# A change to a kernel

A Trainium2 kernel in Tile for eight cores. Each change is traced through the code before it is run; then its result is given, and at the end why.

## The inputs

From the reference program:

~~~python
kernel_name = 'mk_hybrid_d1_jaxref_r8_c20243'
~~~

The reference program's inputs, by name, type and shape, before any split over the cores:

~~~text
L0_attn_a_x: bfloat16 [4, 512, 256]
L0_attn_a_w_qkv: bfloat16 [256, 768]
L0_attn_a_w_out: bfloat16 [256, 256]
L0_attn_a_ln_scale: bfloat16 [16]
L0_attn_a_ln_bias: bfloat16 [16]
L0_attn_b_Wq: bfloat16 [256, 256]
L0_attn_b_Wk: bfloat16 [256, 256]
L0_attn_b_Wv: bfloat16 [256, 256]
L0_attn_b_Wo: bfloat16 [256, 256]
L0_ffn_router_w: bfloat16 [32, 256]
L0_ffn_expert_bias: bfloat16 [32]
L0_ffn_gate_w: bfloat16 [32, 128, 256]
L0_ffn_up_w: bfloat16 [32, 128, 256]
L0_ffn_down_w: bfloat16 [32, 256, 128]
L0_ffn_shared_gate_w: bfloat16 [128, 256]
L0_ffn_shared_up_w: bfloat16 [128, 256]
L0_ffn_shared_down_w: bfloat16 [256, 128]
~~~

## The kernel

This version passes the check below. Lines that stand in the diff are not repeated here, as marked.

~~~python
import numpy as np
import ml_dtypes
import concourse.bass as bass
from concourse import mybir
F32 = mybir.dt.float32
F32R = mybir.dt.float32r
BF = mybir.dt.bfloat16
F16 = mybir.dt.float16
ALU = mybir.AluOpType
AF = mybir.ActivationFunctionType
AX = mybir.AxisListType
LAG = 6
WARM = 8
SHIFT = 42.0
def input_shard_spec():
    return {"L0_attn_a_x": (("core_a", "core_b"), None, None)}
def _tables():
    t = {}
    inv = 1.0 / 10000.0 ** (np.arange(0, 16, 2, dtype=np.float64) / 16)
    dd = np.arange(128) % 16
    def table(tok):
        ang = inv[dd % 8][:, None] * tok[None, :]
        return np.concatenate([np.cos(ang), np.sin(ang) * np.where(dd < 8, 1.0, -1.0)[:, None]], 1).astype(np.float32)
    tok = np.zeros(512)
    r = np.arange(64)
    for kt in range(4):
        tok[kt * 128:kt * 128 + 64] = 2 * (64 * kt + r)
        tok[kt * 128 + 64:kt * 128 + 128] = 2 * (64 * kt + r) + 1
    t["csk"] = table(tok)
    q = np.zeros((2, 128, 576), np.float32)
    for c in range(2):
        q[c, :, :512] = table(2.0 * np.arange(256) + c)
        p = np.arange(128)[:, None]
        i = np.arange(64)[None, :]
        q[c, :, 512:] = np.where(p < 64, p <= i, (p - 64) <= i - 1 + c)
    t["csq"] = q
    blk = np.kron(np.eye(8), np.ones((16, 16)))
    C = np.eye(128) - blk / 16
    P = np.zeros((128, 128))
    for r_ in range(128):
        P[r_, r_ ^ 8] = 1
    con = np.zeros((128, 640), np.float32)
    con[:, 0:128] = C.T
    con[:, 128:256] = (C @ P).T
    con[:, 256:384] = blk / 16
    con[:, 384:512] = np.eye(128)
    for m in range(128):
        con[32 * (m // 32) + 16, 512 + m] = 1
    t["con"] = con
    cb = np.zeros((128, 512 + 128 + 512 + 256 + 1), np.float32)
    cb[:, 0:128] = np.eye(128)
    cb[:, 128:256] = np.eye(128) - 1.0 / 256
    cb[:, 256:384] = -1.0 / 256
    cb[:, 384:512] = 1.0
    o = 640
    for half in range(2):
        for s in range(4):
            for d in range(16):
                cb[64 * half + 16 * s + d, o + 256 * half + 32 * s + d] = 1
                cb[64 * half + 16 * s + d, o + 256 * half + 128 + 32 * s + 16 + d] = 1
    o = 1152
    for half in range(2):
        for s in range(4):
            for d in range(16):
                cb[64 * half + 16 * s + d, o + 128 * half + 32 * s + d] = 1
                cb[64 * half + 16 * s + d, o + 128 * half + 32 * s + 16 + d] = 1
    cb[:, 1408] = -((np.arange(128) % 32) >= 16).astype(np.float32)
    t["cb"] = cb.astype(ml_dtypes.bfloat16)
    rep = np.zeros((16, 128), np.float32)
    for m in range(128):
        rep[m % 16, m] = 1
    t["rep"] = rep.astype(ml_dtypes.bfloat16)
    return t
def kernel(tc, ins, outs):
    nc = tc.nc
    T = _tables()
    D = {k: nc.inline_tensor(v, name="c_" + k) for k, v in T.items()}
# ... lines 78 to 95 stand in the diff
    pd_cm, pdt = phase("pd")
    p2_cm, p2 = phase("p2")
    pa_cm, pa = phase("pa")
    cb = sb.tile([128, 512], BF, name="cb")
    A.dma_start(out=cb[:], in_=D["cb"][:, 0:512])
    wqkv = pa.tile([128, 2, 768], BF, name="wqkv")
    A.dma_start(out=wqkv[:], in_=ins["L0_attn_a_w_qkv"][:, :].rearrange("(c p) n -> p c n", p=128))
    A.preload_act_table_set(EXPSET)
    xk = pa.tile([128, 4, 256], BF, name="xk")
    xv = x[0].rearrange("(k r two) d -> two r k d", r=64, two=2)
    SY.dma_start(out=xk[0:64], in_=xv[0])
    SY.dma_start(out=xk[64:128], in_=xv[1])
    xo = sb.tile([128, 2, 256], BF, name="xo")
    xov = x[0].rearrange("(t p two) d -> two p t d", p=128, two=2)
    csk = pa.tile([128, 1024], F32, name="csk")
    SY.dma_start(out=csk[:], in_=D["csk"][:, :])
    SY.dma_start(out=xo[:], in_=xov[bass.ds(c, 1)].rearrange("o r k d -> (o r) k d"))
    con = sb.tile([128, 640], F32, name="con")
    SY.dma_start(out=con[:], in_=D["con"][:, :])
    csq = sb.tile([128, 576], F32, name="csq")
    SY.dma_start(out=csq[:], in_=D["csq"][bass.ds(c, 1)].rearrange("o p n -> (o p) n"))
    mk = csq[:, 512:576]
    cbs = sb.tile([128, 897], BF, name="cbs")
    SY.dma_start(out=cbs[:], in_=D["cb"][:, 512:1409])
    rep = sb.tile([16, 128], BF, name="rep")
    SY.dma_start(out=rep[:], in_=D["rep"][:, :])
    lnsb = sb.tile([16, 2], BF, name="lnsb")
    SY.dma_start(out=lnsb[:, 0:1], in_=ins["L0_attn_a_ln_scale"][:].rearrange("(p o) -> p o", o=1))
    SY.dma_start(out=lnsb[:, 1:2], in_=ins["L0_attn_a_ln_bias"][:].rearrange("(p o) -> p o", o=1))
    ebias = sb.tile([128, 32], BF, name="ebias")
    woA = pdt.tile([128, 4, 256], BF, name="woA")
    G.memset(woA[:], 0.0)
    wov = ins["L0_attn_a_w_out"][:, :].rearrange("(q s d) n -> s d q n", s=4, d=16)
    sd4 = cbs[:, 128:640]
    sd2 = cbs[:, 640:896]
    identb = cb[:, 0:128]
    ident = con[:, 384:512]
    sel = con[:, 512:640]
    sel4 = con[:, 512:640:32]
    def tr(name, src, shape, pool=None):
# ... lines 136 to 149 stand in the diff
    wkT = tr("wkT", ins["L0_attn_b_Wk"][:, :], [128, 2, 256])
    wvT = tr("wvT", ins["L0_attn_b_Wv"][:, :], [128, 2, 256])
    woT = tr("woT", ins["L0_attn_b_Wo"][:, :], [128, 2, 256])
    eps = sb.tile([128, 1], F32, name="eps")
    V.memset(eps[:], 1e-5)
    zb = sb.tile([128, 512], BF, name="zb")
    V.memset(zb[:], 0.0)
    shift = sb.tile([128, 1], F32, name="shift")
    V.memset(shift[:], -SHIFT)
    o16 = sb.tile([128, 64], F32, name="o16")
    V.memset(o16[:], 1.0)
    wu = med()
    for i in range(11):
        PE.matmul(wu[:], zb[:, 0:128], zb[:], start=True, stop=True)
    Vz = pdt.tile([128, 4, 4, 16, 32], F32R, name="Vz")
    for k in range(4):
        G.memset(Vz[:, k].bitcast(F32), 0.0)
    for k in range(4):
        for q in range(4):
            G.tensor_copy(out=Vz[:, k, q, 0:16:5, 16:32], in_=o16[:].rearrange("p (s d) -> p s d", d=16))
    st = pa.tile([128, 6, 6], F32, name="st")
    mv = pa.tile([128, 6, 2], F32, name="mv")
    ev = pa.tile([128, 6], F32, name="ev")
    evD = pa.tile([128, 6, 128], BF, name="evD")
    def stats(ks, src):
        for j, k in enumerate(ks):
            V.bn_stats(out=st[:, k], in_=src[:, j])
        for k in ks:
            V.bn_aggr(out=mv[:, k], in_=st[:, k])
        V.tensor_scalar(out=ev[:, ks[0]:ks[-1] + 1], in0=mv[:, ks[0]:ks[-1] + 1, 1], scalar1=1e-5, scalar2=1e-5, op0=ALU.add, op1=ALU.mult)
        for k in ks:
# ... lines 181 to 205 stand in the diff
    A.copy(xTq[:], tq[:, 0:512].rearrange("p (c n) -> p c n", c=2))
    Cr = sb.tile([128, 384], F32R, name="Cr")
    V.tensor_copy(out=Cr[:], in_=con[:, 0:384])
    lsb = sb.tile([128, 2], F32, name="lsb")
    K2 = sb.tile([128, 4, 512], F16, name="K2")
    Qh = sb.tile([128, 4, 256], F16, name="Qh")
    Ql = sb.tile([128, 4, 256], F16, name="Ql")
    W2 = [(whi, 0), (whi, 1), (wlo, 0), (wlo, 1)]
# ... lines 214 to 220 stand in the diff
                    PE.matmul(a[:, 256 * g:256 * g + 256], w[:, ch, 128 * g:128 * g + 128], xTq[:, ch], start=n == 0, stop=n == 3)
        else:
            g = int(kind[1])
            for n, (w, ch) in enumerate(W2):
                PE.matmul(a[:, 0:512], w[:, ch, 256 + 128 * g:384 + 128 * g], xT[:, ch], start=n == 0, stop=n == 3)
    def rope(kind):
        a = aps[kind]
        t1 = pa.tile([128, 512], F32R, name="t1", tag="t1", bufs=3)
        t2 = pa.tile([128, 512], F32R, name="t2", tag="t2", bufs=3)
        for i, t in enumerate((t1, t2)):
            if kind == "q":
                tb = csq[:, 256 * i:256 * i + 256].unsqueeze(1).to_broadcast([128, 2, 256])
# ... lines 233 to 243 stand in the diff
        if kind == "q":
            for g in range(2):
                for k in range(2):
                    PE.matmul(var[:, 256 * g + 128 * k:256 * g + 128 * k + 128], ones, evD[:, 4 + k], start=False, stop=(g == 1 and k == 1))
        else:
            for k in range(4):
                PE.matmul(var[:, 128 * k:128 * k + 128], ones, evD[:, k], start=False, stop=k == 3)
    def rstd(kind):
        lnt = pa.tile([128, 512], F32, name="lnt", tag="lnt", bufs=3)
# ... lines 253 to 259 stand in the diff
        zh = p2.tile([128, 512], F16, name="zh", tag="zh", bufs=3)
        zl = p2.tile([128, 512], F16, name="zl", tag="zl", bufs=3)
        A.activation(out=zh[:], in_=z[:], func=AF.Identity, bias=lsb[:, 1:2])
# ... lines 263 to 287 stand in the diff
    stats([4, 5], xo)
    lps = med()
    PE.matmul(lps[:, 0:2], rep[:], lnsb[:], start=True, stop=True)
    V.tensor_copy(out=lsb[:], in_=lps[:, 0:2])
    for kind in KINDS:
        rope(kind)
    square("k0")
    square("q")
    rstd("k0")
    square("k1")
    rstd("q")
    split("k0")
    rstd("k1")
    lnv = pa.tile([128, 4], F32, name="lnv")
# ... lines 302 to 308 stand in the diff
    spread_q(0)
# ... lines 310 to 315 stand in the diff
                o = 256 * (k % 2)
                for n, (w, ch) in enumerate(W2):
                    PE.matmul(vps[:, o:o + 256], xT[:, ch, 128 * k:128 * k + 128], w[:, ch, 512:768], start=n == 0, stop=n == 3)
            for k in (2 * j, 2 * j + 1):
                o = 256 * (k % 2)
                V.tensor_scalar(out=Vz[:, k, :, 0:16:5, 0:16], in0=vps[:, o:o + 256].rearrange("p (q s d) -> p q s d", s=4, d=16),
                                scalar1=rs4[:, k:k + 1], scalar2=None, op0=ALU.mult)
    woAf = sb.tile([128, 4, 256], F32R, name="woAf")
    G.tensor_copy(out=woAf[:], in_=woA[:])
    rw32 = sb.tile([128, 2, 32], F32, name="rw32")
    G.tensor_copy(out=rw32[:], in_=rwT[:])
    sd32 = sb.tile([128, 256], F32R, name="sd32")
    G.tensor_copy(out=sd32[:], in_=sdT[:, 0])
    d32 = sb.tile([128, 8192], F32R, name="d32")
    for j in range(8):
        G.tensor_copy(out=d32[:, 1024 * j:1024 * j + 1024], in_=dT[:, 0, 1024 * j:1024 * j + 1024])
    Vb = mkB = None
    def attn_core(mode, wo, xin, wk, mid=None, warm=0):
        batches = [("X", 0), ("X", 1), ("Y", 0), ("X", 2), ("X", 3)]
        O = []
        def open_acc(n):
            if not O:
                O.extend([med(), med()])
            for i in range(n):
                PE.matmul(O[i % 2][:], zb[:, 0:128], zb[:], start=True, stop=False, skip_group_check=True)
        def oq(q):
            return O[q % 2][:, 256 * (q // 2):256 * (q // 2) + 256]
        tiles = {}
        def segs(b):
            kind, q = batches[b]
            if kind == "X":
# ... lines 347 to 353 stand in the diff
                    for s in range(4):
                        o = 512 * (s % 2) + off
                        PE.matmul(tiles[b][s // 2][:, o:o + n], K2[32 * s:32 * s + 32, q, 128 * kt:128 * kt + 128],
                                  Qt[32 * s:32 * s + 32, q, 64 * kt:256], start=ps_ == 0, stop=ps_ == 1)
        sm = {}
        def diag(t, kind):
            if kind == "X":
                return [(t[:].rearrange("p (h n) -> p h n", n=256)[:, :, 0:64], 4),
                        (t[:].rearrange("p (h n) -> p h n", n=512)[:, :, 448:512], 2)]
            return [(t[:].rearrange("p (h n) -> p h n", n=128)[:, :, 0:64], 8)]
        def elem(u):
            b = u // 2
            src = tiles[b][u % 2]
            s4 = wk.tile([128, 1024], F32R if mode == "A" else BF, name="s4", tag="s4", bufs=3)
            if mode == "A":
                s2 = wk.tile([128, 1024], F32, name="s2", tag="s2", bufs=3)
                A.activation(out=s2[:], in_=src[:], func=AF.Square)
                for dv, m in diag(s2, batches[b][0]):
                    G.tensor_tensor(out=dv, in0=dv, in1=mk.unsqueeze(1).to_broadcast([128, m, 64]), op=ALU.mult)
                V.tensor_tensor(out=s4[:], in0=s2[:], in1=s2[:], op=ALU.mult)
            else:
                A.activation(out=s4[:], in_=src[:], func=AF.Exp, scale=0.25, bias=shift[:])
                for dv, m in diag(s4, batches[b][0]):
                    V.tensor_tensor(out=dv, in0=dv, in1=mkB[:].unsqueeze(1).to_broadcast([128, m, 64]), op=ALU.min)
            sm[u] = s4
        def av(u):
            b = u // 2
            if mode == "B":
                if u % 2 == 0:
                    return
                for (q, kt, off) in segs(b):
                    n = 256 - 64 * kt
                    for s in range(4):
                        o = 512 * (s % 2) + off
                        PE.matmul(oq(q)[32 * s:32 * s + 32, 64 * kt:256], Vb[:, kt, 4 * q + s], sm[u - 1 + s // 2][:, o:o + n],
                                  start=False, stop=(u == 9 and kt == 3), skip_group_check=True)
                return
            for s in (2 * (u % 2), 2 * (u % 2) + 1):
                for (q, kt, off) in segs(b):
                    n = 256 - 64 * kt
                    o = 512 * (s % 2) + off
                    PE.matmul(oq(q)[:, 64 * kt:256], Vz[:, kt, q, 4 * s:4 * s + 4, :].rearrange("p a b -> p (a b)"),
                              sm[u][:, o:o + n], start=False, stop=(u == 9 and s == 3 and kt == 3), skip_group_check=True)
        oT = wk.tile([128, 4, 256], F32R, name="oT")
        den = wk.tile([128, 4, 8], F32, name="den")
        den3 = wk.tile([128, 256], F32, name="den3")
        rc = wk.tile([128, 4, 8], F32, name="rc")
        osbs, dns = {}, {}
        def post_copy(q):
# ... lines 403 to 409 stand in the diff
            if mode == "B":
                V.tensor_copy(out=den[:, q], in_=dn[:, 0:8])
        def post_norm(q):
            dn = dns[q]
# ... lines 414 to 434 stand in the diff
            if b == 4:
                post_copy(2)
            av(2 * b)
            if b == 3:
                post_den(0)
                post_den(1)
            if b == 4:
                post_den(2)
            av(2 * b + 1)
# ... lines 444 to 455 stand in the diff
            V.tensor_copy(out=den3[:], in_=dn[:, 0:256])
        r3 = wk.tile([128, 256], F32, name="r3")
        xr = sb.tile([128, 2, 256], F32, name="x1", tag="xr", bufs=2)
        for t in range(2):
# ... lines 460 to 473 stand in the diff
            A.activation(out=l_[:, t:t + 1], in_=m_[:, t, 1:2], func=AF.Ln, bias=eps[:])
# ... lines 475 to 482 stand in the diff
        x16 = pf.tile([128, 2, 256], F16, name="x16")
# ... lines 484 to 490 stand in the diff
        def s64(n):
            return pf.tile([128, 2, 32], F32, name=n)
        l = lg[:, 0:64].rearrange("p (t e) -> p t e", e=32)
        ab, e, l1, tt_, rl, sp, sc, se, pn = (s64(n) for n in ("ab", "e", "l1", "tt", "rl", "sp", "sc", "se", "pn"))
        A.activation(out=ab[:], in_=l, func=AF.Abs)
        A.activation(out=e[:], in_=ab[:], func=AF.Exp, scale=-1.0)
        A.activation(out=l1[:], in_=e[:], func=AF.Ln, bias=1.0)
        V.tensor_scalar(out=rl[:], in0=l, scalar1=0.0, scalar2=None, op0=ALU.max)
        V.tensor_scalar(out=tt_[:], in0=e[:], scalar1=-0.5, scalar2=1.0, op0=ALU.mult, op1=ALU.add)
        V.tensor_tensor(out=tt_[:], in0=tt_[:], in1=e[:], op=ALU.mult)
        V.tensor_tensor(out=tt_[:], in0=tt_[:], in1=l1[:], op=ALU.max)
        V.scalar_tensor_tensor(out=sp[:], in0=tt_[:], scalar=1e-12, in1=rl[:], op0=ALU.max, op1=ALU.add)
        A.activation(out=sp[:], in_=sp[:], func=AF.Ln)
        V.tensor_scalar(out=rl[:], in0=l, scalar1=27.6310211, scalar2=0.0, op0=ALU.add, op1=ALU.min)
        V.tensor_tensor(out=sp[:], in0=sp[:], in1=rl[:], op=ALU.add)
        A.activation(out=sc[:], in_=sp[:], func=AF.Exp, scale=0.5)
        V.tensor_tensor(out=se[:], in0=sc[:], in1=ebias[:].unsqueeze(1).to_broadcast([128, 2, 32]), op=ALU.add)
        m8 = pf.tile([128, 2, 8], F32, name="m8")
        sm = pf.tile([128, 2], F32, name="sm")
        for t in range(2):
            V.max(out=m8[:, t], in_=se[:, t])
            V.scalar_tensor_tensor(out=pn[:, t], in0=se[:, t], scalar=m8[:, t, 3:4], in1=sc[:, t], op0=ALU.is_ge, op1=ALU.mult)
        A.preload_act_table_set(SILUSET)
        V.tensor_reduce(out=sm[:], in_=pn[:], axis=AX.X, op=ALU.add)
        V.tensor_scalar(out=sm[:], in0=sm[:], scalar1=1e-20, scalar2=None, op0=ALU.add)
        V.reciprocal(out=sm[:], in_=sm[:])
        for t in range(2):
            V.tensor_scalar(out=pn[:, t], in0=pn[:, t], scalar1=sm[:, t:t + 1], scalar2=None, op0=ALU.mult)
        y = []
# ... lines 520 to 526 stand in the diff
                ws, n = [(gT, uT, 256 * i), (gT, uT, 256 * i + 128)], 512
# ... lines 528 to 538 stand in the diff
            SU[i] = (sg, uc)
        def mul(i):
            sg, uc = SU[i]
            n = 256 if i < 0 else 512
            if i >= 0:
                G.tensor_tensor(out=uc[:], in0=uc[:], in1=pb[i // 4][:, 2 * (i % 4):2 * (i % 4) + 2].rearrange("p a b -> p (a b)"), op=ALU.mult)
            h = pf.tile([128, 512], F32R, name="h", tag="h", bufs=3)
            V.tensor_tensor(out=h[:, 0:n], in0=sg[:, 0:n], in1=uc[:, 0:n], op=ALU.mult)
            Hs[i] = h
        def down(i):
            for j in range(1 if i < 0 else 2):
                rhs = sd32[:] if i < 0 else d32[:, 512 * i + 256 * j:512 * i + 256 * j + 256]
                for t in range(2):
# ... lines 552 to 558 stand in the diff
            V.tensor_copy(out=pT16[:], in_=pT[0:32, 0:256])
            pd = dr.tile([32, 256], F16, name="pd" + nm)
            SY.dma_start(out=pd[:], in_=pT16[:])
            for j in range(4):
                t = pf.tile([128, 8, 256], F16, name=f"pb{j}")
                SY.dma_start(out=t[:], in_=pd[8 * j:8 * j + 8, :].partition_broadcast(128))
                pb.append(t)
            y.extend([med(), med()])
        for i in range(-1, 16 + LAG):
            if i < 16:
                gu(i)
            if i == 15:
                A.preload_act_table_set(EXPSET)
            if i == 1:
                bcast_p()
            if i == 2:
                mul(-1)
                down(-1)
            if i - LAG >= 0:
                mul(i - LAG)
                down(i - LAG)
        xout = sb.tile([128, 2, 256], F32, name="xo" + nm, tag="xr", bufs=2)
        for t in range(2):
            V.tensor_tensor(out=xout[:, t], in0=y[t][:, 0:256], in1=xin[:, t], op=ALU.add)
# ... lines 583 to 589 stand in the diff
    pw_cm, pw = phase("pw", reuse_waits="tile")
    Vb = pw.tile([128, 4, 16, 32], F16, name="Vb")
    mkB = pw.tile([128, 64], BF, name="mkB")
    G.memset(Vb[:], 1.0)
    cm, pf = phase("f1", reuse_waits="tile")
    x2 = ffn(x1, "f1", pf)
    wq2 = pw.tile([128, 2, 4, 4, 2, 16], BF, name="wq2")
    wk2 = pw.tile([128, 2, 4, 4, 2, 16], BF, name="wk2")
    for w2, w in ((wq2, wqT), (wk2, wkT)):
# ... lines 599 to 609 stand in the diff
    mine = wk.tile([128, 2, 2, 256], BF, name="mine")
    for t in range(2):
        A.copy(mine[:, 0, :, 128 * t:128 * t + 128], tps[t])
        V.tensor_tensor(out=mine[:, 1, :, 128 * t:128 * t + 128], in0=tps[t], in1=mine[:, 0, :, 128 * t:128 * t + 128], op=ALU.subtract)
    every = wk.tile([128, 8, 1024], BF, name="every")
    with tc.collective(replica_groups=[list(range(8))], shared_outs=[every[:]], sems=1) as cc:
        (recv,) = cc.sems
        cc.remote_dma_broadcast_einops(every[:], mine[:].rearrange("p a b c -> p (a b c)"), remote_sem=recv, repeat="R p f -> S p R f")
        cc.wait_inc(recv, 16, acquire=[every[:]])
    xb = wk.tile([128, 4, 4, 2, 64], BF, name="xb")
    V.tensor_copy(out=xb[:, :, :, 0, :], in_=mine[:].rearrange("p a b (k r) -> p (a b) k r", r=64))
    ev8 = every[:].rearrange("p (b o) f -> p b o f", o=2)[:, bass.ds(pid // 2, 1), bass.ds(1 - c, 1), :].rearrange("p b o (a k r) -> p (b o a) k r", k=4, r=64)
# ... lines 622 to 628 stand in the diff
        V.tensor_tensor(out=Ql[:, q], in0=qp[:, 0:256], in1=Qh[:, q], op=ALU.subtract)
    G.tensor_scalar(out=mkB[:], in0=mk, scalar1=3e38, scalar2=None, op0=ALU.mult)
# ... lines 631 to 647 stand in the diff
    cm, pf = phase("f2", reuse_waits="tile")
    x4 = ffn(x3, "f2", pf)
    cm.__exit__(None, None, None)
    cm, pf = phase("fin", reuse_waits="tile")
    yb = pf.tile([128, 512], BF, name="yb")
    V.tensor_copy(out=yb[:], in_=x4[:].rearrange("p a b -> p (a b)"))
    fin = pf.tile([128, 8, 512], BF, name="fin")
    with tc.collective(replica_groups=[list(range(8))], shared_outs=[fin[:]], sems=1) as cc:
        (recv,) = cc.sems
        cc.remote_dma_broadcast_einops(fin[:], yb[:], remote_sem=recv, repeat="R p f -> S p R f")
        cc.wait_inc(recv, 16, acquire=[fin[:]])
    for r in range(8):
        ov = out[r // 2].rearrange("(t p two) d -> two p t d", p=128, two=2)[r % 2]
        SY.dma_start(out=ov, in_=fin[:, r].rearrange("p (t d) -> p t d", d=256))
    cm.__exit__(None, None, None)
~~~

## The check

Each version is built for the chip and then run in the instruction-level simulator with its race detector on. The run must end, and the outputs must be finite and agree with the reference within bounds. A version can fail by a data race, a semaphore race, a deadlock, NaN or inf, wrong values, a read of memory that it has not written, or a refusal by the build. The simulator fills memory that was never written with NaN and refuses most reads of bytes that still belong to an earlier tile. Tile gives a tile its slot at its first write; tiles of one tag take their slots in the order in which the code first writes them, while other ready work may be reordered; a deadlock over slots is found when the kernel is built.

## Change 1, to the kernel above

~~~diff
--- before.py
+++ after.py
@@ -78,18 +78,29 @@
     pid = nc.partition_id()
     with tc.tile_pool(name="sb", bufs=1) as sb, \
             tc.tile_pool(name="dr", bufs=1, space=bass.MemoryType.DRAM) as dr, \
-            tc.tile_pool(name="ps", bufs=3, space=bass.MemoryType.PSUM) as ps, \
-            tc.tile_pool(name="pm", bufs=2, space=bass.MemoryType.PSUM) as pm, \
+            tc.tile_pool(name="ps", bufs=1, space=bass.MemoryType.PSUM) as ps, \
             tc.manual_schedule(engines={mybir.EngineType.Activation, mybir.EngineType.PE}):
-        _body(tc, nc, ins, outs[0], D, ins["L0_attn_a_x"], pid, sb, dr, ps, pm)
-def _body(tc, nc, ins, out, D, x, pid, sb, dr, ps, pm):
+        _body(tc, nc, ins, outs[0], D, ins["L0_attn_a_x"], pid, sb, dr, ps)
+def _body(tc, nc, ins, out, D, x, pid, sb, dr, ps):
     V, A, G, PE, SY = nc.vector, nc.scalar, nc.gpsimd, nc.tensor, nc.sync
     c = pid % 2
     EXPSET, SILUSET = "natural_log_exp_and_others", "silu_and_others"
-    def big(dt=F32):
-        return ps.tile([128, 1024 if dt == F32 else 2048], dt, name="big", tag="big")
+    ring = {"r": 0, "m": 0, "n": 0}
+    def bank(b, n, dt=F32):
+        ring["n"] += 1
+        return ps.tile([128, n * (512 if dt == F32 else 1024)], dt, name="ps%d" % ring["n"], offset=2048 * b)
+    def one(dt=F32):
+        b = ring["r"] % 6
+        ring["r"] += 1
+        return bank(b, 1, dt)
+    def two():
+        ring["r"] += ring["r"] % 2
+        b = ring["r"] % 6
+        ring["r"] += 2
+        return bank(b, 2)
     def med():
-        return pm.tile([128, 512], F32, name="med", tag="med")
+        ring["m"] += 1
+        return bank(6 + ring["m"] % 2, 1)
     def phase(name, **k):
         cm = tc.tile_pool(name=name, bufs=1, **k)
         return cm, cm.__enter__()
@@ -136,14 +147,14 @@
         t = (pool or sb).tile(shape, BF, name=name)
         SY.dma_start_transpose(out=t[:], in_=src)
         return t
+    dT = tr("dT", ins["L0_ffn_down_w"][:, :, :].rearrange("e d i -> (e d) i"), [128, 1, 8192], pdt)
+    SY.dma_start(out=ebias[:], in_=ins["L0_ffn_expert_bias"][:].partition_broadcast(128))
+    for j in range(4):
+        SY.dma_start(out=woA[32 * j:32 * j + 16], in_=wov[j])
     rwT = tr("rwT", ins["L0_ffn_router_w"][:, :], [128, 2, 32])
     sgT = tr("sgT", ins["L0_ffn_shared_gate_w"][:, :], [128, 2, 128])
     suT = tr("suT", ins["L0_ffn_shared_up_w"][:, :], [128, 2, 128])
     sdT = tr("sdT", ins["L0_ffn_shared_down_w"][:, :], [128, 1, 256])
-    SY.dma_start(out=ebias[:], in_=ins["L0_ffn_expert_bias"][:].partition_broadcast(128))
-    for j in range(4):
-        SY.dma_start(out=woA[32 * j:32 * j + 16], in_=wov[j])
-    dT = tr("dT", ins["L0_ffn_down_w"][:, :, :].rearrange("e d i -> (e d) i"), [128, 1, 8192], pdt)
     gT = tr("gT", ins["L0_ffn_gate_w"][:, :, :].rearrange("e i d -> (e i) d"), [128, 2, 4096])
     uT = tr("uT", ins["L0_ffn_up_w"][:, :, :].rearrange("e i d -> (e i) d"), [128, 2, 4096])
     wqT = tr("wqT", ins["L0_attn_b_Wq"][:, :], [128, 2, 256])
@@ -181,25 +192,26 @@
             V.tensor_scalar(out=evD[:, k], in0=identb, scalar1=ev[:, k:k + 1], scalar2=None, op0=ALU.mult)
     whi = p2.tile([128, 2, 768], BF, name="whi")
     wlo = p2.tile([128, 2, 768], BF, name="wlo")
-    def centre(a, b, wc, step):
+    def centre(a, b):
         n = b - a
+        wcs = [one(), one()]
         for ch in range(2):
             for k in range(2):
-                PE.matmul(wc[:, step * ch:step * ch + n], cb[:, 128:256] if k == ch else cb[:, 256:384], wqkv[:, k, a:b], start=k == 0, stop=k == 1)
+                PE.matmul(wcs[ch][:, 0:n], cb[:, 128:256] if k == ch else cb[:, 256:384], wqkv[:, k, a:b], start=k == 0, stop=k == 1)
         for ch in range(2):
-            A.copy(whi[:, ch, a:b], wc[:, step * ch:step * ch + n])
+            A.copy(whi[:, ch, a:b], wcs[ch][:, 0:n])
         for ch in range(2):
-            V.tensor_tensor(out=wlo[:, ch, a:b], in0=wc[:, step * ch:step * ch + n], in1=whi[:, ch, a:b], op=ALU.subtract)
-    centre(0, 512, big(), 512)
+            V.tensor_tensor(out=wlo[:, ch, a:b], in0=wcs[ch][:, 0:n], in1=whi[:, ch, a:b], op=ALU.subtract)
+    centre(0, 512)
     xT = p2.tile([128, 2, 512], BF, name="xT")
-    tp = big(BF)
+    tp = [one(BF), one(BF)]
     for ch in range(2):
         for k in range(4):
-            PE.transpose(out=tp[:, 1024 * ch + 128 * k:1024 * ch + 128 * k + 128], in_=xk[:, k, 128 * ch:128 * ch + 128], identity=identb)
-    V.tensor_copy(out=xT[:, 0], in_=tp[:, 0:512])
-    A.copy(xT[:, 1], tp[:, 1024:1536])
+            PE.transpose(out=tp[ch][:, 128 * k:128 * k + 128], in_=xk[:, k, 128 * ch:128 * ch + 128], identity=identb)
+    V.tensor_copy(out=xT[:, 0], in_=tp[0][:, 0:512])
+    A.copy(xT[:, 1], tp[1][:, 0:512])
     xTq = pa.tile([128, 2, 256], BF, name="xTq")
-    tq = big(BF)
+    tq = one(BF)
     for ch in range(2):
         for k in range(2):
             PE.transpose(out=tq[:, 256 * ch + 128 * k:256 * ch + 128 * k + 128], in_=xo[:, k, 128 * ch:128 * ch + 128], identity=identb)
@@ -214,7 +226,7 @@
     KINDS = ("k0", "q", "k1")
     aps, zs, lns, vrs = {}, {}, {}, {}
     def proj(kind):
-        a = aps[kind] = big()
+        a = aps[kind] = one()
         if kind == "q":
             for g in range(2):
                 for n, (w, ch) in enumerate(W2):
@@ -233,11 +245,12 @@
                 V.tensor_tensor(out=t[:].rearrange("p (g n) -> p g n", g=2), in0=a[:, 0:512].rearrange("p (g n) -> p g n", g=2), in1=tb, op=ALU.mult)
             else:
                 V.tensor_tensor(out=t[:], in0=a[:, 0:512], in1=csk[:, 512 * i:512 * i + 512], op=ALU.mult)
-        PE.matmul(a[:, 512:1024], Cr[:, 0:128], t1[:], start=True, stop=False)
-        PE.matmul(a[:, 512:1024], Cr[:, 128:256], t2[:], start=False, stop=True)
+        a = aps[kind] = one()
+        PE.matmul(a[:], Cr[:, 0:128], t1[:], start=True, stop=False)
+        PE.matmul(a[:], Cr[:, 128:256], t2[:], start=False, stop=True)
     def square(kind):
         sq = pa.tile([128, 512], F32R, name="sq", tag="sq", bufs=3)
-        A.activation(out=sq[:], in_=aps[kind][:, 512:1024], func=AF.Square)
+        A.activation(out=sq[:], in_=aps[kind][:], func=AF.Square)
         var = vrs[kind] = med()
         PE.matmul(var[:], Cr[:, 256:384], sq[:], start=True, stop=False)
         ones = cb[:, 384:512]
@@ -253,7 +266,7 @@
         A.activation(out=lnt[:], in_=vrs[kind][:], func=AF.Ln)
         A.activation(out=lnt[:], in_=lnt[:], func=AF.Exp, scale=-0.5)
         z = p2.tile([128, 512], F32, name="z", tag="z", bufs=2)
-        V.scalar_tensor_tensor(out=z[:], in0=aps[kind][:, 512:1024], scalar=lsb[:, 0:1], in1=lnt[:], op0=ALU.mult, op1=ALU.mult)
+        V.scalar_tensor_tensor(out=z[:], in0=aps[kind][:], scalar=lsb[:, 0:1], in1=lnt[:], op0=ALU.mult, op1=ALU.mult)
         zs[kind] = z
     def split(kind):
         z = zs[kind]
@@ -263,25 +276,26 @@
         V.scalar_tensor_tensor(out=zl[:], in0=z[:], scalar=lsb[:, 1:2], in1=zh[:], op0=ALU.add, op1=ALU.subtract)
         zs[kind] = (zh, zl)
     def spread_q(g):
-        zh, zl = zs["q"]
-        p = big()
-        for half in range(2):
-            sd = sd2[:, 128 * half:128 * half + 128]
-            PE.matmul(p[:, 256 * half:256 * half + 256], sd, zh[:, 256 * g:256 * g + 256], start=True, stop=True)
-        for half in range(2):
-            sd = sd2[:, 128 * half:128 * half + 128]
-            PE.matmul(p[:, 512 + 256 * half:768 + 256 * half], sd, zl[:, 256 * g:256 * g + 256], start=True, stop=True)
-        V.tensor_copy(out=Qh[:, 2 * g:2 * g + 2].rearrange("p a b -> p (a b)"), in_=p[:, 0:512])
-        A.copy(Ql[:, 2 * g:2 * g + 2].rearrange("p a b -> p (a b)"), p[:, 512:1024])
+        for part, dst in ((0, Qh), (1, Ql)):
+            p = one()
+            for half in range(2):
+                PE.matmul(p[:, 256 * half:256 * half + 256], sd2[:, 128 * half:128 * half + 128], zs["q"][part][:, 256 * g:256 * g + 256], start=True, stop=True)
+            o = dst[:, 2 * g:2 * g + 2].rearrange("p a b -> p (a b)")
+            if part:
+                A.copy(o, p[:])
+            else:
+                V.tensor_copy(out=o, in_=p[:])
     def spread_k(g):
         zh, zl = zs["k%d" % g]
-        p = big()
         for half in range(2):
             o = 256 * half
-            PE.matmul(p[:, 512 * half:512 * half + 512], sd4[:, o:o + 128], zh[:], start=True, stop=False)
-            PE.matmul(p[:, 512 * half:512 * half + 512], sd4[:, o + 128:o + 256], zl[:], start=False, stop=True)
-        V.tensor_copy(out=K2[:, 2 * g], in_=p[:, 0:512])
-        A.copy(K2[:, 2 * g + 1], p[:, 512:1024])
+            p = one()
+            PE.matmul(p[:], sd4[:, o:o + 128], zh[:], start=True, stop=False)
+            PE.matmul(p[:], sd4[:, o + 128:o + 256], zl[:], start=False, stop=True)
+            if half:
+                A.copy(K2[:, 2 * g + 1], p[:])
+            else:
+                V.tensor_copy(out=K2[:, 2 * g], in_=p[:])
     for kind in KINDS:
         proj(kind)
     stats([0, 1, 2, 3], xk)
@@ -302,7 +316,7 @@
     rs4 = p2.tile([128, 4], F32, name="rs4")
     A.activation(out=lnv[:], in_=mv[:, 0:4, 1], func=AF.Ln, bias=eps[:])
     A.activation(out=rs4[:], in_=lnv[:], func=AF.Exp, scale=-0.5)
-    centre(512, 768, med(), 256)
+    centre(512, 768)
     split("q")
     spread_k(0)
     split("k1")
@@ -310,6 +324,7 @@
     def rest_of_prep():
         spread_q(1)
         spread_k(1)
+    def values_of_prep():
         for j in range(2):
             vps = med()
             for k in (2 * j, 2 * j + 1):
@@ -347,7 +362,7 @@
                 return [(q, 0, 0), (q, 1, 256), (q, 3, 448)]
             return [(qq, 2, 128 * qq) for qq in range(4)]
         def s_mm(b):
-            tiles[b] = [big(), big()]
+            tiles[b] = [two(), two()]
             for (q, kt, off) in segs(b):
                 n = 256 - 64 * kt
                 for ps_, Qt in enumerate((Qh, Ql)):
@@ -403,7 +418,7 @@
             osbs[q] = wk.tile([128, 256], F32, name="osb", tag="osb", bufs=3)
             A.copy(osbs[q][:], oq(q))
         def post_den(q):
-            dn = dns[q] = big()
+            dn = dns[q] = one()
             for t in range(2):
                 PE.matmul(dn[:, 4 * t:4 * t + 4], osbs[q][:, 128 * t:128 * t + 128], sel4, start=True, stop=True)
             V.reciprocal(out=rc[:, q], in_=dn[:, 0:8])
@@ -414,21 +429,25 @@
             rx = wk.tile([128, 8, 32], F32, name="rx", tag="rx", bufs=2)
             V.tensor_copy(out=rx[:], in_=rc[:, q].unsqueeze(2).to_broadcast([128, 8, 32]))
             for t in range(2):
-                PE.matmul(dn[:, 512 + 128 * t:640 + 128 * t], rx[:, 4 * t:4 * t + 4].rearrange("p a b -> p (a b)"), ident, start=True, stop=True)
-            V.tensor_tensor(out=oT[:, q], in0=osbs[q][:], in1=dn[:, 512:768], op=ALU.mult)
+                PE.matmul(dn[:, 256 + 128 * t:384 + 128 * t], rx[:, 4 * t:4 * t + 4].rearrange("p a b -> p (a b)"), ident, start=True, stop=True)
+            V.tensor_tensor(out=oT[:, q], in0=osbs[q][:], in1=dn[:, 256:512], op=ALU.mult)
         def outproj(pj, q, ts):
             for t in ts:
-                PE.matmul(pj[:, 512 * t:512 * t + 256], oT[:, q, 128 * t:128 * t + 128], wo[:, q], start=q == 0, stop=q == 3)
+                PE.matmul(pj[t][:, 0:256], oT[:, q, 128 * t:128 * t + 128], wo[:, q], start=q == 0, stop=q == 3)
         s_mm(0)
+        elem(0)
         if mid is not None:
-            mid()
+            mid[0]()
+        elem(1)
+        s_mm(1)
+        if mid is not None:
+            mid[1]()
+        open_acc(2 + warm)
         for b in range(5):
-            elem(2 * b)
-            elem(2 * b + 1)
             if b < 4:
-                s_mm(b + 1)
-            if b == 0:
-                open_acc(2 + warm)
+                elem(2 * b + 2)
+            if b < 3:
+                s_mm(b + 2)
             if b == 3:
                 post_copy(0)
                 post_copy(1)
@@ -444,12 +463,14 @@
             if b == 3:
                 post_norm(0)
                 post_norm(1)
-        pj = big()
+            if b < 4:
+                elem(2 * b + 3)
+        pj = [one(), one()]
         post_copy(3)
         post_norm(2)
         outproj(pj, 0, (0, 1))
         outproj(pj, 1, (0, 1))
-        dn = big()
+        dn = one()
         PE.matmul(dn[:, 0:256], sel, osbs[3][:], start=True, stop=True)
         outproj(pj, 2, (0, 1))
         if mode == "B":
@@ -460,14 +481,14 @@
             V.reciprocal(out=r3[:, 128 * t:128 * t + 128], in_=dn[:, 128 * t:128 * t + 128])
             V.tensor_tensor(out=oT[:, 3, 128 * t:128 * t + 128], in0=osbs[3][:, 128 * t:128 * t + 128], in1=r3[:, 128 * t:128 * t + 128], op=ALU.mult)
             outproj(pj, 3, (t,))
-            V.tensor_tensor(out=xr[:, t], in0=pj[:, 512 * t:512 * t + 256], in1=xin[:, t], op=ALU.add)
+            V.tensor_tensor(out=xr[:, t], in0=pj[t][:, 0:256], in1=xin[:, t], op=ALU.add)
         return xr
     def layernorm(xin, nm):
         s_ = sb.tile([128, 2, 6], F32, name="st" + nm)
         m_ = sb.tile([128, 2, 2], F32, name="mv" + nm)
         l_ = sb.tile([128, 2], F32, name="l" + nm)
         xn = sb.tile([128, 2, 256], F32, name="xn" + nm, tag="xn")
-        tp = big()
+        tp = [one(), one()]
         for t in range(2):
             V.bn_stats(out=s_[:, t], in_=xin[:, t])
             V.bn_aggr(out=m_[:, t], in_=s_[:, t])
@@ -475,8 +496,8 @@
             A.activation(out=l_[:, t:t + 1], in_=l_[:, t:t + 1], func=AF.Exp, scale=-0.5)
             V.tensor_scalar(out=xn[:, t], in0=xin[:, t], scalar1=m_[:, t, 0:1], scalar2=l_[:, t:t + 1], op0=ALU.subtract, op1=ALU.mult)
             for ch in range(2):
-                PE.transpose(out=tp[:, 512 * t + 128 * ch:512 * t + 128 * ch + 128], in_=xn[:, t, 128 * ch:128 * ch + 128], identity=ident)
-        return [tp[:, 512 * t:512 * t + 256].rearrange("p (c n) -> p c n", n=128) for t in range(2)]
+                PE.transpose(out=tp[t][:, 128 * ch:128 * ch + 128], in_=xn[:, t, 128 * ch:128 * ch + 128], identity=ident)
+        return [tp[t][:, 0:256].rearrange("p (c n) -> p c n", n=128) for t in range(2)]
     def ffn(xin, nm, pf):
         tps = layernorm(xin, nm)
         x32 = pf.tile([128, 2, 256], F32, name="x32")
@@ -484,7 +505,7 @@
         for t in range(2):
             V.tensor_copy(out=x32[:, :, 128 * t:128 * t + 128], in_=tps[t])
             A.copy(x16[:, :, 128 * t:128 * t + 128], x32[:, :, 128 * t:128 * t + 128])
-        lg = med()
+        lg = one()
         for t in range(2):
             for ch in range(2):
                 PE.matmul(lg[:, 32 * t:32 * t + 32], x32[:, ch, 128 * t:128 * t + 128], rw32[:, ch], start=ch == 0, stop=ch == 1)
@@ -520,7 +541,7 @@
         pb = []
         SU, Hs = {}, {}
         def gu(i):
-            P = big()
+            P = [one(), one()]
             if i < 0:
                 ws, n = [(sgT, suT, 0)], 256
             else:
@@ -528,11 +549,11 @@
             for b in range(2):
                 for j, w in enumerate(ws):
                     for ch in range(2):
-                        PE.matmul(P[:, 512 * b + 256 * j:512 * b + 256 * j + 256], w[b][:, ch, w[2]:w[2] + 128], x16[:, ch], start=ch == 0, stop=ch == 1)
+                        PE.matmul(P[b][:, 256 * j:256 * j + 256], w[b][:, ch, w[2]:w[2] + 128], x16[:, ch], start=ch == 0, stop=ch == 1)
             gc = pf.tile([128, 512], F32, name="gc", tag="gc", bufs=2)
-            V.tensor_scalar(out=gc[:, 0:n], in0=P[:, 0:n], scalar1=7.0, scalar2=-7.0, op0=ALU.min, op1=ALU.max)
+            V.tensor_scalar(out=gc[:, 0:n], in0=P[0][:, 0:n], scalar1=7.0, scalar2=-7.0, op0=ALU.min, op1=ALU.max)
             uc = pf.tile([128, 512], F32, name="uc", tag="uc", bufs=LAG + 2)
-            A.copy(uc[:, 0:n], P[:, 512:512 + n])
+            A.copy(uc[:, 0:n], P[1][:, 0:n])
             sg = pf.tile([128, 512], F32, name="sg", tag="sg", bufs=LAG + 2)
             A.activation(out=sg[:, 0:n], in_=gc[:, 0:n], func=AF.Silu)
             V.tensor_scalar(out=uc[:, 0:n], in0=uc[:, 0:n], scalar1=7.0, scalar2=-7.0, op0=ALU.min, op1=ALU.max)
@@ -552,7 +573,7 @@
                     PE.matmul(y[t][:, 0:256], Hs[i][:, 256 * j + 128 * t:256 * j + 128 * t + 128], rhs,
                               start=i < 0, stop=(i == 15 and j == 1))
         def bcast_p():
-            pT = med()
+            pT = one()
             for t in range(2):
                 PE.transpose(out=pT[0:32, 128 * t:128 * t + 128], in_=pn[:, t], identity=ident)
             pT16 = pf.tile([32, 256], F16, name="pT16")
@@ -583,7 +604,7 @@
         return xout
     pa_cm.__exit__(None, None, None)
     cm, wk = phase("wa", reuse_waits="tile")
-    x1 = attn_core("A", woAf, xo, wk, rest_of_prep, WARM)
+    x1 = attn_core("A", woAf, xo, wk, (rest_of_prep, values_of_prep), WARM)
     cm.__exit__(None, None, None)
     p2_cm.__exit__(None, None, None)
     pd_cm.__exit__(None, None, None)
@@ -599,11 +620,12 @@
         for ch in range(2):
             for j in range(2):
                 G.tensor_copy(out=w2[:, ch, :, :, j, :], in_=w[:, ch].rearrange("p (q s d) -> p q s d", s=4, d=16))
-    woq = big()
+    woq = [one(), one()]
     woB = pw.tile([128, 4, 256], F32R, name="woB")
     for q in range(4):
-        PE.matmul(woq[:, 256 * q:256 * q + 256], sd4[:, 256 * (q % 2):128 + 256 * (q % 2)], woT[:, q // 2], start=True, stop=True)
-    V.tensor_copy(out=woB[:].rearrange("p a b -> p (a b)"), in_=woq[:])
+        PE.matmul(woq[q // 2][:, 256 * (q % 2):256 * (q % 2) + 256], sd4[:, 256 * (q % 2):128 + 256 * (q % 2)], woT[:, q // 2], start=True, stop=True)
+    for j in range(2):
+        V.tensor_copy(out=woB[:, 2 * j:2 * j + 2].rearrange("p a b -> p (a b)"), in_=woq[j][:])
     cm.__exit__(None, None, None)
     cm, wk = phase("wb", reuse_waits="tile")
     tps = layernorm(x2, "b")
@@ -622,7 +644,7 @@
     V.tensor_copy(out=xb[:, :, :, 1, :], in_=ev8)
     xbk = xb[:].rearrange("p a k s r -> p a (k s r)")
     for q in range(4):
-        qp = big()
+        qp = one()
         for n in range(4):
             PE.matmul(qp[:, 0:256], wq2[:, n % 2, q].rearrange("p s j d -> p (s j d)"), mine[:, n // 2, n % 2], start=n == 0, stop=n == 3)
         A.copy(Qh[:, q], qp[:, 0:256])
@@ -631,17 +653,20 @@
     nmk = sb.tile([128, 1], F32, name="nmk")
     V.tensor_copy(out=nmk[:], in_=cbs[:, 896:897])
     for q in range(4):
-        kp = big()
+        kp = one()
         for n in range(4):
             PE.matmul(kp[:, 0:512], wk2[:, n % 2, q].rearrange("p s j d -> p (s j d)"), xbk[:, n], start=n == 0, stop=n == 3)
         A.copy(K2[:, q], kp[:, 0:512])
         V.scalar_tensor_tensor(out=K2[:, q], in0=K2[:, q], scalar=nmk[:], in1=kp[:, 0:512], op0=ALU.mult, op1=ALU.add)
-    vp = big()
-    for k in range(4):
-        for n in range(4):
-            PE.matmul(vp[:, 256 * k:256 * k + 256], xbk[:, n, 128 * k:128 * k + 128], wvT[:, n % 2], start=n == 0, stop=n == 3)
-    for k in range(4):
-        V.tensor_copy(out=Vb[:, k, :, 0:16], in_=vp[:, 256 * k:256 * k + 256].rearrange("p (h d) -> p h d", d=16))
+    for j in range(2):
+        vp = one()
+        for k in (2 * j, 2 * j + 1):
+            o = 256 * (k % 2)
+            for n in range(4):
+                PE.matmul(vp[:, o:o + 256], xbk[:, n, 128 * k:128 * k + 128], wvT[:, n % 2], start=n == 0, stop=n == 3)
+        for k in (2 * j, 2 * j + 1):
+            o = 256 * (k % 2)
+            V.tensor_copy(out=Vb[:, k, :, 0:16], in_=vp[:, o:o + 256].rearrange("p (h d) -> p h d", d=16))
     x3 = attn_core("B", woB, x2, wk)
     cm.__exit__(None, None, None)
     pw_cm.__exit__(None, None, None)
~~~

### Trace

1. The hunks, in order.
- Pools: `ps` (bufs 3) and `pm` (bufs 2) become one `ps` with fixed offsets. `one()` and `two()` cycle banks 0-5; `med()` alternates banks 6 and 7.
- DMA order: `dT`, `ebias` and `woA` move ahead of `rwT`.
- `centre`, `tp`, `tq`, `proj`, `rope`, `square`, `rstd`, the spreads: two-bank tiles become single banks, and `rope` takes a fresh bank.
- `rest_of_prep` is split; `values_of_prep` gets the `Vz` part.
- `attn_core`: `s_mm` uses `two()`; `elem`, `s_mm`, `av` are reordered; `dn` shrinks to one bank; `pj` becomes two.
- `layernorm`, `lg`, `gu`, `pT`, `woq`, `qp`, `kp`, `vp` use `one()`.

2. Bank geometry. `bank(b, n, dt)` asks for n*512 fp32 or n*1024 bf16, so n*2048 bytes at `offset=2048 * b`. The Trainium skill's PSUM page gives eight 2 KiB banks per partition. `med` lands on 12288 or 14336 and ends at 16384 at most. `two()` makes r even first, so b is 0, 2 or 4 and the tile ends by bank 5. No overrun and no matmul across a bank.

3. A fixed ring can make PE wait for a bank whose reader depends on later PE work. Does preparation do that? `centre(0, 512)` takes 0,1; `tp` 2,3; `tq` 4; `proj` k0, q, k1 take 5, 0, 1. Banks 0 and 1 are read by `A.copy(whi...)` and the `wlo` subtract, which `proj` needs anyway. `rope` reads 5, 0, 1 into t1 and t2 and writes 2, 3, 4 (r=11), whose readers are the `xT` and `xTq` copies. `centre(512, 768)` takes 5 and 0, both drained by `rope`. `spread_k(0)` takes 1,2 and `spread_q(0)` 3,4 (r=17); their last readers, the `rstd` z lines, stand earlier. Every reader precedes its rewriter.

4. `med` before attention: `wu` 7, `lps` 6, var k0 7, q 6, k1 7. Could k1 overwrite k0's variance? `rstd("k0")` comes before `square("k1")`, so its Ln reads first. `values_of_prep` then takes 6 and 7, after `rstd("q")` and `rstd("k1")`; O takes 6 and 7 after both `Vz` multiplies.

5. Attention A, first trips. `s_mm(0)`: r 17 to 18, tiles at 0-1 and 2-3, r=22. `elem(0)` reads 0-1. `mid[0]` runs `spread_q(1)` on 4,5 and `spread_k(1)` on 0,1, r=26: bank 0 waits only for `elem(0)`'s Square, already earlier on ScalarE. `elem(1)` reads 2-3. `s_mm(1)` takes 2-3 and 4-5, r=30. Does it use unwritten K2 or Q? Batch 1 is ("X", 1), group 1, filled by `spread_k(0)` and `spread_q(0)`. The "Y" batch needs all groups, and `mid[0]` has filled them by then.

6. Loop. b=0: `elem(2)` reads 2-3, `s_mm(2)` writes 0-1 and 2-3 (r=34), av 0 and 1, then `elem(3)` reads 4-5. b=1: `elem(4)` reads 0-1, `s_mm(3)` writes 4-5 and 0-1 (r=38), and `elem(5)` reads 2-3. b=2: `elem(6)` reads 4-5, `s_mm(4)` writes 2-3 and 4-5 (r=42), and `elem(7)` reads 0-1. b=3: `elem(8)` reads 2-3, `post_den` takes 0 and 1, and `elem(9)` reads 4-5. b=4: `post_den(2)` takes 2, then `pj` 3,4 and the last `dn` 5 (r=48). Each bank's `elem` stands before its rewrite.

7. Do three `s4` slots suffice with the early `elem`? `sm[0]`, `sm[1]`, `sm[2]` fill them; `elem(3)` follows `av(1)`, after which two are free in either mode. In mode B, `av(odd)` reads `sm[u - 1 + s // 2]`, and `elem(9)` comes after `av(7)`, leaving at most 8 and 9 live. `elem` covers 0 to 9 once: 0 and 1 outside, 2b+2 and 2b+3 for b below 4. `av(8)` has `elem(8)` and `av(9)` has `elem(9)`. No slot cycle.

8. `post_norm` now writes `dn[:, 256 + 128 * t:...]` in the bank where VectorE reads `dn[:, 0:8]`. The skill's PSUM page makes a PE write beside a VectorE read of one bank an error, and a `start=True` clears bits, not data. `rx` needs `rc`, so the reciprocal is done. Mode B's `den` copy is not in that chain, but it reads the same tile earlier in code and Tile serializes same-bank accesses by two engines within a tensor. Columns 0:8 also keep their data.

9. Accumulation. `outproj` opens `pj[t]` with `q == 0`, each t alone in its bank; the final add for t=0 reads bank 3 while t=1 works in bank 4. `woq` and `vp` put two groups in a bank one after the other in disjoint columns, so a later clear touches only finished sums.

10. FFN. r=48: `tp` 0,1; `lg` 2; `gu(-1)` 3,4; `gu(0)` 5,0; `gu(1)` 1,2; `pT` 3; `gu(2)` 4,5. Does `gu(1)` on bank 2 wait on something later? `lg`'s readers are the Abs and the two `rl` lines, all before the loop and independent of `gu`. `pT` on 3 follows the `gc` read of `P[0]`. `y` holds 6 and 7 throughout, and no other `med` is taken until attention B. `gu(3)` takes 0,1 and `gu(15)` 0,1 again, r=86; from `gu(3)` on each pair returns at every third `gu` call.

11. Attention B. `woq` 2,3; layernorm 4,5; `qp` 0-3; `kp` 4,5,0,1; `vp` 2,3; r=100. `kp` on 4,5 follows the `mine` copy and subtract; `vp` on 2 follows the `Ql` subtract for q=2. `s_mm(0)` takes 4-5 and 0-1, `s_mm(1)` 2-3 and 4-5 after `elem(0)`: the rotation of step 6, ending at r=120, so `post_den(0)` is bank 0 again.

12. DMA order: `woA`'s loads still follow `G.memset(woA[:], 0.0)` in code, and Tile serializes transposing DMAs across streams. `values_of_prep` still writes `Vz` before the first `av`, with `whi`, `wlo`, `rs4` and `xT` in pool p2, still open.

13. New operands are matmuls into PSUM, and ScalarE and VectorE copies out of it; GpSimd gets no PSUM operand. Shapes of the `woB` halves (512) and the spread outputs match.

14. Weighing: no bank is rewritten before its readers in code order, and no slot is requested from a later reader. The riskiest access is `s_mm(b + 2)` rewriting the pair `elem(2 * b + 2)` reads; that `elem` stands just before it. What remains is how the builder treats `offset`, which the printed lines do not settle. The forecast is a pass.

Verdict before the run: it passes the check (chance of passing: 82 in 100).

### Result

The version passed the check.

## Why change 1 passed

A near version deadlocked:

~~~text
concourse.bass_interp.DeadlockException: Deadlock detected!
Tile ps27_457 (needed by I-458, InstMatmult from kernel.py::293) is waiting for a slot of tag 'offset=0 bytes=2048 bufs=1 align_bytes=32' of pool 'ps' (bufs=1); live tiles on the bytes of that tag's free slots: ps23_423.
If tiles on the same bytes must be live at the same time, give one of them other bytes, for example with offset= or a larger ring window.
Core 0, ins I-459, InstMatmult from kernel.py::294 deadlocked waiting for instruction I-458, InstMatmult from kernel.py::293 to start in instruction I-459
[cut]
~~~

From that version to this one:

~~~diff
--- before.py
+++ after.py
@@ -325,4 +325,5 @@
         spread_q(1)
         spread_k(1)
+    def values_of_prep():
         for j in range(2):
             vps = med()
@@ -435,11 +436,15 @@
                 PE.matmul(pj[t][:, 0:256], oT[:, q, 128 * t:128 * t + 128], wo[:, q], start=q == 0, stop=q == 3)
         s_mm(0)
+        elem(0)
         if mid is not None:
-            mid()
+            mid[0]()
+        elem(1)
         s_mm(1)
+        if mid is not None:
+            mid[1]()
         open_acc(2 + warm)
         for b in range(5):
-            elem(2 * b)
-            elem(2 * b + 1)
+            if b < 4:
+                elem(2 * b + 2)
             if b < 3:
                 s_mm(b + 2)
@@ -459,4 +464,6 @@
                 post_norm(0)
                 post_norm(1)
+            if b < 4:
+                elem(2 * b + 3)
         pj = [one(), one()]
         post_copy(3)
@@ -598,5 +605,5 @@
     pa_cm.__exit__(None, None, None)
     cm, wk = phase("wa", reuse_waits="tile")
-    x1 = attn_core("A", woAf, xo, wk, rest_of_prep, WARM)
+    x1 = attn_core("A", woAf, xo, wk, (rest_of_prep, values_of_prep), WARM)
     cm.__exit__(None, None, None)
     p2_cm.__exit__(None, None, None)
~~~

`ring["r"]` stands at 22 after `s_mm(0)`, whose two tiles hold banks 0-1 and 2-3. `spread_q(1)` takes banks 4 and 5, and the first half of `spread_k(1)` takes bank 0. That half can start only when `elem(0)` has read the first tile. ScalarE and PE keep code order under `tc.manual_schedule`. The new order puts `elem(0)` before `mid[0]()`, so its Square precedes ScalarE's copies in the spreads and depends on no later PE work.

The near version called `mid()` directly after `s_mm(0)`, with `elem(2 * b)` only in the later loop. Counting `bank()` calls from `wu` makes `ps23` the first tile of `s_mm(0)` and `ps27` the first half of `spread_k(1)`. The message names the same pair: `ps27_457` waits for `offset=0` while `ps23_423` is live. The remaining link is likely, from the code: `elem(0)` stood behind `A.copy(K2[:, 2 * g + 1], p[:])`, which needs the second half, and that is queued on PE behind the blocked matmul.

The deciding rule comes from code and message: a ring bank's last reader must not wait, through its data or its engine's kept order, for work that needs the bank's next tile. The later `elem` moves and `values_of_prep` were not run separately.

On a chip. No chip run of this version is shown, and a pass in the simulator leaves that open.

The trace in hindsight. The forecast was right. Step 5 decided it: "bank 0 waits only for `elem(0)`'s Square, already earlier on ScalarE" is the line the near version lacked. One detail of step 3 is false: bank 1, which `spread_k(0)` takes first, was last read by the `rope("k1")` multiplies and not by an `rstd` z line; that reader also stands earlier, so the step's conclusion holds. Recounting gives 17, 22, 26, 30, 48, 86, 100 and 120 for `ring["r"]`, as written. Step 14 called the `s_mm(b + 2)` rewrite the riskiest access; the failure seen lay instead at `spread_k(1)` on bank 0, which step 5 had closed. The pass settles the doubt in step 14 on how the builder treats `offset`, for this layout in the simulator.

To carry over. When pooled PSUM tiles become a fixed-offset ring on engines kept in code order, count each tile's bank and check that the previous tile's last reader does not wait, through its data or its engine's kept order, for any instruction that needs the new tile, including those in helper calls placed between producer and reader.
